# Delta-rule attention layer followed by a top-two mixture-of-experts feed-forward layer

A Trainium2 kernel in raw Bass, and a series of changes to it. Each change is traced through the code, then its result is given.

`ffn` walks `NB` = 16 blocks of `TB` = 512 tokens and runs eight experts per block, while the next block's routing is prepared in between; `attention` runs a pipeline of steps whose body takes up to four stages `f`, `g`, `t` and `s`. Each engine has its own instruction stream, and counted semaphores such as `up_done`, `ts_ready` and `prod_read` order the streams. In `ffn` the matmul operands are split into a rounded high part and a low remainder, and the products high·high, high·low and low·high are summed in PSUM. In `ffn` the buffer `tr` holds in turn the transposed activations, the gate logits and the transposed scales, and `up` has two expert slots. In `attention` the list `PRODUCTS` builds a block inverse by doubling the block edge from 16 to 32 to 64, through `tp`, `tu` and `tt`.

## The inputs

The reference program's inputs, by name, type and shape:

~~~text
L0_attn_x: float32 [2, 4096, 256]
L0_attn_Wq: float32 [256, 256]
L0_attn_Wk: float32 [256, 256]
L0_attn_Wv: float32 [256, 256]
L0_attn_Wb: float32 [256, 4]
L0_attn_conv_q_w: float32 [256, 1, 4]
L0_attn_conv_k_w: float32 [256, 1, 4]
L0_attn_conv_v_w: float32 [256, 1, 4]
L0_attn_rms_w: float32 [64]
L0_attn_Wo: float32 [256, 256]
L0_ffn_gate_w: float32 [256, 8]
L0_ffn_w1: float32 [8, 256, 128]
L0_ffn_w2: float32 [8, 128, 256]
L0_ffn_w3: float32 [8, 256, 128]
~~~

## The kernel

This version passes the check below. Parts that the changes do not touch are left out, as marked.

~~~python
from contextlib import ExitStack
from types import SimpleNamespace
import concourse.bass as bass
from concourse import mybir
P = 128
B, L, DM = 2, 4096, 256
NT = B * L // P
KC = DM // P
E, HF = 8, 128
TPB = 4
TB = TPB * P
H, D, KW = 4, 64, 4
PR = H // 2
NB = NT // TPB
EPS = 1e-5
F32 = mybir.dt.float32
F32R = mybir.dt.float32r
ALU = mybir.AluOpType
ACT = mybir.ActivationFunctionType
AX = mybir.AxisListType
def wait(eng, sem, value):
    if not (isinstance(value, int) and value <= 0):
        eng.wait_ge(sem, value)
def pass_by(eng, passed):
    eng.sem_inc(passed, 1)
def blocks_of(eng, body, count):
    body(0, 0, 0)
    body(0, 1, 1)
    with eng.Fori(1, count // 2 - 1) as i:
        body(i, 0, None)
        body(i, 1, None)
    body(count // 2 - 1, 0, count - 2)
    body(count // 2 - 1, 1, count - 1)
def allocate_weights(ctx, nc):
    def sb(n, shape, dt=F32):
        return ctx.enter_context(nc.sbuf_tensor(n, shape, dt))
    return SimpleNamespace(
        w1s=sb("w1s", [P, 2, KC, E, HF], F32R), w3s=sb("w3s", [P, 2, KC, E, HF], F32R),
        w2s=sb("w2s", [P, 2, E, DM], F32R), gws=sb("gws", [P, 2, KC, E], F32R),
        wqkv=sb("wqkv", [P, 2, KC, 3, DM], F32R), wbs=sb("wbs", [P, 2, KC, H], F32R),
        wos=sb("wos", [P, 2, PR, DM], F32R), taps=sb("taps", [P, 3, PR, KW]),
        ident=sb("ident", [P, P]))
def ffn(nc, name, src, dst, s_dram, kept, fresh=None):
    ctx = ExitStack()
    with ctx:
        def sb(n, shape, dt=F32):
            return ctx.enter_context(nc.sbuf_tensor(f"{name}_{n}", shape, dt))
        def sem(n):
            return ctx.enter_context(nc.semaphore(f"{name}_{n}"))
        w1s, w3s, w2s, gws, ident = kept.w1s, kept.w3s, kept.w2s, kept.gws, kept.ident
        if fresh:
            stage = sb("stage", [P, 2, E * DM])
            gstage = sb("gstage", [P, KC, E])
            astage = stage[:, 1].rearrange("p (j c d) -> p j c d", j=4, c=KC)
            bstage = sb("bstage", [P, KC, H])
            rms2 = sb("rms2", [P, 1])
        mhalf = sb("mhalf", [P, TPB])
        xin = sb("xin", [P, 2, TPB, DM])
        stats = sb("stats", [P, TPB, 6])
        mv = sb("mv", [P, TPB, 2])
        var_eps = sb("var_eps", [P, TPB])
        rstd = sb("rstd", [P, TPB])
        xn = sb("xn", [P, TPB, DM])
        xhi = sb("xhi", [P, 2, KC, TB], F32R)
        xlo = sb("xlo", [P, 2, KC, TB], F32R)
        lgT = sb("lgT", [E, TB])
        lmax = sb("lmax", [P, TPB])
        lsub = sb("lsub", [P, TPB, E])
        lexp = sb("lexp", [P, TPB, E])
        lsum = sb("lsum", [P, TPB])
        linv = sb("linv", [P, TPB])
        score = sb("score", [P, TPB, 2 * E])
        top = sb("top", [P, TPB, 8])
        rest = sb("rest", [P, TPB, 2 * E])
        scale = sb("scale", [P, TPB, E])
        scT = sb("scT", [E, TB])
        scB = sb("scB", [P, 2, E, TB])
        ts = sb("ts", [P, 2, 2, TB])
        sil = sb("sil", [P, 2, TB])
        hid = sb("hid", [P, 2, TB])
        hhi = sb("hhi", [P, 4, TB], F32R)
        hlo = sb("hlo", [P, 4, TB], F32R)
        xres = sb("xres", [P, TPB, DM])
        def pt(n, shape):
            return ctx.enter_context(nc.psum_tensor(f"{name}_{n}", shape, F32))
# ... lines 86 to 88 left out
        if fresh:
            s_w = [sem(f"w_loaded{j}") for j in range(2)]
            w_hi, w_lo, id_set, attn_loaded, attn_scaled, attn_hi, attn_lo = (sem(n) for n in (
                "w_hi", "w_lo", "id_set", "attn_loaded", "attn_scaled", "attn_hi", "attn_lo"))
        consts = sem("consts")
        passed = sem("passed")
        x_loaded = [sem(f"x_loaded{j}") for j in range(2)]
        res_loaded = sem("res_loaded")
        stats_ready = sem("stats_ready")
        stats_part = sem("stats_part")
        rstd_part = sem("rstd_part")
        rstd_ready = sem("rstd_ready")
        xn_ready = sem("xn_ready")
        xT_done = sem("xT_done")
        xhi_ready = sem("xhi_ready")
        xlo_ready = sem("xlo_ready")
        lgT_done = sem("lgT_done")
        lgT_copied = sem("lgT_copied")
        lg_done = sem("lg_done")
        lsub_ready = sem("lsub_ready")
        lexp_ready = sem("lexp_ready")
        chain = sem("route_chain")
        scale_ready = sem("scale_ready")
        scT_done = sem("scT_done")
        scT_copied = sem("scT_copied")
        sc_stored = sem("sc_stored")
        scB_loaded = [sem(f"scB_loaded{j}") for j in range(2)]
        up_done = sem("up_done")
        ts_ready = sem("ts_ready")
        sil_ready = sem("sil_ready")
        hid_ready = sem("hid_ready")
        hhi_ready = sem("hhi_ready")
# ... lines 121 to 124 left out
        CH = 7
# ... lines 126 to 128 left out
        sets = [] if not fresh else [(fresh.w1.rearrange("e (c p) h -> p c e h", p=P), w1s),
                (fresh.w3.rearrange("e (c p) h -> p c e h", p=P), w3s),
                (fresh.w2.rearrange("e h d -> h e d"), w2s)]
        def flat(w, part):
            a = w[:, part]
            return a.rearrange("p c e h -> p (c e h)") if len(a.shape) == 4 else a.rearrange("p e d -> p (e d)")
# ... lines 135 to 138 left out
        def _(sp):
            def load_x(m, i, c):
                wait(sp, xn_ready, m - 1)
                sp.dma_start(xin[:, c % 2], x_v[m]).then_inc(x_loaded[c % 2], 16)
# ... lines 143 to 157 left out
            def load_attention_weights():
                sp.wait_ge(w_lo, 3)
                for j, w in enumerate((fresh.wk, fresh.wv, fresh.wq, fresh.wo)):
                    sp.dma_start(astage[:, j], w.rearrange("(c p) n -> p c n", p=P)).then_inc(attn_loaded, 16)
                sp.dma_start(bstage[:], fresh.wb.rearrange("(c p) n -> p c n", p=P)).then_inc(attn_loaded, 16)
                for j, w in enumerate((fresh.ck, fresh.cv, fresh.cq)):
                    sp.dma_start(kept.taps[:, j], w.rearrange("(r p) o k -> p r (o k)", p=P)).then_inc(attn_loaded, 16)
# ... lines 165 to 167 left out
            if fresh:
                sp.dma_start(gstage[:], fresh.gate_w.rearrange("(c p) e -> p c e", p=P)).then_inc(s_w[0], 16)
            load_x(0, 0, 0)
            load_x(1, 0, 1)
# ... lines 172 to 184 left out
            def body(i, c, n):
                n = 2 * i + c if n is None else n
                if not (isinstance(n, int) and n == 0):
                    store(n - 1)
                    load_res(n)
                if not (isinstance(n, int) and n + 2 >= NB):
                    load_x(n + 2, i, c + 2)
                if not (isinstance(n, int) and n + 1 >= NB):
                    spread(n + 1, c + 1)
                if fresh and isinstance(n, int) and n == 0:
                    load_attention_weights()
# ... lines 196 to 199 left out
        def _(pe):
            TERMS = [(0, 0), (0, 1), (1, 0)]
            def transposes(m):
                pe.wait_ge(xn_ready, m + 1)
                wait(pe, scT_copied, m)
                for j in range(TPB):
                    for q in range(KC):
                        last = pe.transpose(tr[:, q, j * P:(j + 1) * P], xn[:, j, q * P:(q + 1) * P], ident[:])
                last.then_inc(xT_done, 1)
            def logits(m, c):
                pe.wait_ge(xhi_ready, m + 1)
                pe.wait_ge(xlo_ready, m + 1)
                for k, (a, b) in enumerate(TERMS):
                    for q in range(KC):
                        last = pe.matmul(tr[0:E, 0, :], gws[:, a, q, :], (xhi, xlo)[b][:, c % 2, q, :],
                                         start=(k == 0 and q == 0), stop=(k == 2 and q == KC - 1))
                last.then_inc(lgT_done, 1)
            def logits_back(m):
                pe.wait_ge(lgT_copied, m + 1)
                pass_by(pe, passed)
                for j in range(TPB):
                    last = pe.transpose(tr[:, 1, j * E:(j + 1) * E], lgT[:, j * P:(j + 1) * P], ident[0:E, 0:E])
                last.then_inc(lg_done, 1)
            def scales_up(m):
                pe.wait_ge(scale_ready, m + 1)
                for j in range(TPB):
                    last = pe.transpose(tr[0:E, 0, j * P:(j + 1) * P], scale[:, j, :], ident[:])
                last.then_inc(scT_done, 1)
            def expert_up(n, c, k):
                g = E * n + k
                if k == 0:
                    pe.wait_ge(xhi_ready, n + 1)
                    pe.wait_ge(xlo_ready, n + 1)
                wait(pe, ts_ready, g - 1)
                for o, w in enumerate((w1s, w3s)):
                    for t, (a, b) in enumerate(TERMS):
                        for q in range(KC):
                            last = pe.matmul(up[:, k % 2, o, :], w[:, a, q, k, :], (xhi, xlo)[b][:, c % 2, q, :],
                                             start=(t == 0 and q == 0), stop=(t == 2 and q == KC - 1))
                last.then_inc(up_done, 1)
            def expert_down(n, k):
                g = E * n + k
                pe.wait_ge(hhi_ready, g + 1)
                pe.wait_ge(hlo_ready, g + 1)
                if k == 0:
                    wait(pe, y_read, n)
                for j in range(TPB):
                    for t, (a, b) in enumerate(TERMS):
                        last = pe.matmul(yb[:, j, :], (hhi, hlo)[b][:, k % 4, j * P:(j + 1) * P], w2s[:, a, k, :],
                                         start=(k == 0 and t == 0 and j % 2 == 0),
                                         stop=(k == E - 1 and t == 2), skip_group_check=True)
                last.then_inc(down_done, 1)
            if fresh:
                pe.wait_ge(id_set, 2)
            transposes(0)
            if fresh:
                pe.wait_ge(w_hi, 1)
                pe.wait_ge(w_lo, 1)
            logits(0, 0)
            logits_back(0)
            scales_up(0)
            if fresh:
                pe.wait_ge(w_hi, 4)
                pe.wait_ge(w_lo, 4)
            def body(i, c, n):
                n = 2 * i + c if n is None else n
                first, last = isinstance(n, int) and n == 0, isinstance(n, int) and n + 1 >= NB
                for k in range(E):
                    if k == 3 and not last:
                        logits_back(n + 1)
                    expert_up(n, c, k)
                    if k >= 2:
                        expert_down(n, k - 2)
                    elif not first:
                        expert_down(n - 1, E + k - 2)
                    if not last:
                        if k == 0:
                            transposes(n + 1)
                        if k == 1:
                            logits(n + 1, c + 1)
                        if k == 5:
                            scales_up(n + 1)
            blocks_of(pe, body, NB)
            expert_down(NB - 1, E - 2)
            expert_down(NB - 1, E - 1)
        @block.vector
        def _(dve):
# ... lines 287 to 297 left out
            def normalize(m, c):
                dve.wait_ge(rstd_ready, m + 1)
                wait(dve, xT_done, m)
                for j in range(TPB):
                    last = dve.tensor_scalar(xn[:, j, :], xin[:, c % 2, j, :], mv[:, j, 0:1], rstd[:, j:j + 1],
                                             ALU.subtract, ALU.mult)
                last.then_inc(xn_ready, 1)
            def low_part(m, c):
                dve.wait_ge(xhi_ready, m + 1)
                wait(dve, up_done, E * (m - 1))
                dve.tensor_tensor(xlo[:, c % 2], tr[:], xhi[:, c % 2].bitcast(F32), ALU.subtract).then_inc(xlo_ready, 1)
            def logits_copy(m):
                dve.wait_ge(lgT_done, m + 1)
                wait(dve, lg_done, m)
                dve.tensor_copy(lgT[:], tr[0:E, 0, :]).then_inc(lgT_copied, 1)
            def minus_max(m):
                dve.wait_ge(lg_done, m + 1)
                lg = tr[:, 1, 0:TPB * E].rearrange("p (j e) -> p j e", e=E)
                dve.tensor_reduce(lmax[:], lg, AX.X, ALU.max).then_inc(chain, 1)
                dve.wait_ge(chain, CH * m + 1)
                wait(dve, lexp_ready, m)
                dve.tensor_tensor(lsub[:], lg, lmax[:].unsqueeze(2).broadcast_to([P, TPB, E]), ALU.subtract)\
                   .then_inc(lsub_ready, 1)
            def top_two(m):
                dve.wait_ge(lexp_ready, m + 1)
                dve.tensor_reduce(lsum[:], lexp[:], AX.X, ALU.add).then_inc(chain, 1)
                dve.wait_ge(chain, CH * m + 2)
                dve.reciprocal(linv[:], lsum[:]).then_inc(chain, 1)
                dve.wait_ge(chain, CH * m + 3)
                dve.tensor_tensor(score[:, :, 0:E], lexp[:], linv[:].unsqueeze(2).broadcast_to([P, TPB, E]),
                                  ALU.mult).then_inc(chain, 1)
                dve.wait_ge(chain, CH * m + 4)
                pass_by(dve, passed)
                for j in range(TPB):
                    last = dve.max(top[:, j, :], score[:, j, 0:E])
                last.then_inc(chain, 1)
                dve.wait_ge(chain, CH * m + 5)
                dve.memset(top[:, :, 2:8], -1.0).then_inc(chain, 1)
                dve.wait_ge(chain, CH * m + 6)
                pass_by(dve, passed)
                for j in range(TPB):
                    last = dve.match_replace(rest[:, j, :], top[:, j, :], score[:, j, :], 0.0)
                last.then_inc(chain, 1)
                dve.wait_ge(chain, CH * m + 7)
                wait(dve, scT_done, m)
                dve.tensor_tensor(scale[:], score[:, :, 0:E], rest[:, :, 0:E], ALU.subtract).then_inc(scale_ready, 1)
            def scales_copy(m):
                dve.wait_ge(scT_done, m + 1)
                wait(dve, sc_stored, 16 * m)
                dve.tensor_copy(scT[:], tr[0:E, 0, :]).then_inc(scT_copied, 1)
            def scaled(n, c, k):
                g = E * n + k
# ... lines 350 to 352 left out
                wait(dve, hid_ready, g - 1)
                s = scB[:, c % 2, k, :].unsqueeze(1).broadcast_to([P, 2, TB])
                dve.tensor_tensor(ts[:, k % 2], up[:, k % 2], s, ALU.mult).then_inc(ts_ready, 1)
            def hidden(n, k):
                g = E * n + k
                dve.wait_ge(sil_ready, g + 1)
                dve.wait_ge(ts_ready, g + 1)
                wait(dve, hlo_ready, g - 1)
                dve.tensor_tensor(hid[:, k % 2], ts[:, k % 2, 1], sil[:, k % 2], ALU.mult).then_inc(hid_ready, 1)
            def residual(n):
                dve.wait_ge(down_done, E * (n + 1))
                dve.wait_ge(res_loaded, 16 * (n + 1))
                dve.scalar_tensor_tensor(xres[:], yb[:], 0.5, xres[:], ALU.mult, ALU.add).then_inc(y_read, 1)
            def split_weights(k):
                if not fresh:
                    return
                dve.wait_ge(w_hi, k + 1)
                hi, lo = (gws[:, 0], gws[:, 1]) if k == 0 else (flat(sets[k - 1][1], 0), flat(sets[k - 1][1], 1))
                raw = gstage[:] if k == 0 else stage[:, (k - 1) % 2]
                dve.tensor_tensor(lo, raw, hi.bitcast(F32), ALU.subtract).then_inc(w_lo, 1)
            def split_attention_weights(k):
                if k == 2:
                    dve.wait_ge(attn_loaded, 16 * 10)
                    dve.tensor_scalar(astage[:, 3], astage[:, 3], rms2[:, 0:1], None, ALU.mult).then_inc(attn_scaled, 1)
                else:
                    dve.wait_ge(attn_hi, k - 2)
                    hi, lo, raw = attention_sets[k - 3]
                    dve.tensor_tensor(lo, raw, hi.bitcast(F32), ALU.subtract).then_inc(attn_lo, 1)
            dve.memset(score[:], -1.0).then_inc(consts, 1)
            split_weights(0)
# ... lines 383 to 395 left out
            def body(i, c, n):
                n = 2 * i + c if n is None else n
                first, last = isinstance(n, int) and n == 0, isinstance(n, int) and n + 1 >= NB
                for k in range(E):
                    if k > 0:
                        hidden(n, k - 1)
                    elif not first:
                        hidden(n - 1, E - 1)
                    scaled(n, c, k)
                    if k == 1 and not first:
                        residual(n - 1)
                    if not last:
                        if k == 0:
                            low_part(n + 1, c + 1)
                        if k == 1:
                            logits_copy(n + 1)
                        if k == 3:
                            minus_max(n + 1)
                        if k == 4:
                            top_two(n + 1)
                        if k == 6:
                            scales_copy(n + 1)
                    if fresh and isinstance(n, int) and n == 1 and k >= 2:
                        split_attention_weights(k)
                    if not (isinstance(n, int) and n + 2 >= NB):
                        if k == 5:
                            ln_stats(n + 2, c + 2, i)
                        if k == 7:
                            normalize(n + 2, c + 2)
# ... lines 425 to 428 left out
        def _(act):
            def high_part(m, c):
                act.wait_ge(xT_done, m + 1)
                wait(act, up_done, E * (m - 1))
                act.activation(xhi[:, c % 2], tr[:], ACT.Copy).then_inc(xhi_ready, 1)
            def exps(m):
                act.wait_ge(lsub_ready, m + 1)
                act.activation(lexp[:], lsub[:], ACT.Exp).then_inc(lexp_ready, 1)
            def silu(n, k):
                g = E * n + k
                act.wait_ge(ts_ready, g + 1)
                wait(act, hid_ready, g - 1)
                act.activation(sil[:, k % 2], ts[:, k % 2, 0], ACT.Silu).then_inc(sil_ready, 1)
            def high_hidden(n, k):
                g = E * n + k
                act.wait_ge(hid_ready, g + 1)
                wait(act, down_done, g - 3)
                act.activation(hhi[:, k % 4], hid[:, k % 2], ACT.Copy).then_inc(hhi_ready, 1)
            def round_weights(k):
                if not fresh:
                    return
                if k == 0:
                    act.wait_ge(s_w[0], 16)
                    act.activation(gws[:, 0], gstage[:], ACT.Copy).then_inc(w_hi, 1)
                    return
                act.wait_ge(s_w[1], (32, 64, 80)[k - 1])
                act.activation(flat(sets[k - 1][1], 0), stage[:, (k - 1) % 2], ACT.Copy).then_inc(w_hi, 1)
            def round_attention_weights(k):
                act.wait_ge(attn_loaded, 16 * 10)
                act.wait_ge(attn_scaled, 1)
                hi, _, raw = attention_sets[k - 3]
                act.activation(hi, raw, ACT.Copy).then_inc(attn_hi, 1)
            round_weights(0)
            high_part(0, 0)
            round_weights(1)
            exps(0)
            round_weights(2)
            round_weights(3)
            def body(i, c, n):
                n = 2 * i + c if n is None else n
                first, last = isinstance(n, int) and n == 0, isinstance(n, int) and n + 1 >= NB
                for k in range(E):
                    if k > 0:
                        high_hidden(n, k - 1)
                    elif not first:
                        high_hidden(n - 1, E - 1)
                    silu(n, k)
                    if not last:
                        if k == 0:
                            high_part(n + 1, c + 1)
                        if k == 3:
                            exps(n + 1)
                    if fresh and isinstance(n, int) and n == 1 and k >= 3:
                        round_attention_weights(k)
# ... lines 483 to 485 left out
        def _(pool):
            pool.memset(mhalf[:], -0.5).then_inc(rstd_part, 1)
            if fresh:
                pool.memset(ident[:], 0.0).then_inc(id_set, 1)
                pool.wait_ge(id_set, 1)
                pool.affine_select(out=ident[:], in_=ident[:], compare_op=ALU.not_equal, fill=1.0, base=0,
                                   pattern=[[-1, P]], channel_multiplier=1).then_inc(id_set, 1)
            def inverse_std(m):
                pool.wait_ge(stats_ready, m + 1)
                wait(pool, xn_ready, m)
                pass_by(pool, passed)
                pool.tensor_scalar(var_eps[:], mv[:, :, 1], EPS, None, ALU.add).then_inc(rstd_part, 1)
                pool.wait_ge(rstd_part, m + 2)
                pool.tensor_tensor(rstd[:], var_eps[:], mhalf[:], ALU.pow).then_inc(rstd_ready, 1)
# ... lines 500 to 507 left out
            def body(i, c, n):
                n = 2 * i + c if n is None else n
                first, last = isinstance(n, int) and n == 0, isinstance(n, int) and n + 1 >= NB
                if not first:
                    low_hidden(n - 1, E - 1)
                for k in range(1, E):
                    low_hidden(n, k - 1)
                    if k == 6 and not (isinstance(n, int) and n + 2 >= NB):
                        inverse_std(n + 2)
            blocks_of(pool, body, NB)
            low_hidden(NB - 1, E - 1)
def attention(nc, name, src, dst, n_dram, t_dram, kept):
    ctx = ExitStack()
    NS = L // P
    SB = 16
    NBK = P // SB
    BP = NBK * 2 * H
    PRODUCTS = [(16, "X"), (16, "U"), (16, "T"), (32, "X"), (32, "U"), (32, "T"), (64, "X"), (64, "U")]
    NP = len(PRODUCTS)
    NQ = 10
    T0 = NQ - NP
    with ctx:
        def sb(n, shape, dt=F32):
            return ctx.enter_context(nc.sbuf_tensor(f"{name}_{n}", shape, dt))
        def sem(n):
            return ctx.enter_context(nc.semaphore(f"{name}_{n}"))
        def sems(n, k):
            return [sem(f"{n}{j}") for j in range(k)]
# ... lines 536 to 587 left out
        def pt(n, shape):
            return ctx.enter_context(nc.psum_tensor(f"{name}_{n}", shape, F32))
# ... lines 590 to 617 left out
        TERMS = [(0, 0), (0, 1), (1, 0)]
        SOLVE = 2 * SB - 2
        def after(f):
            m, par, turn = f
            return m + 1, (par + 1) % 4, turn + par % 2
# ... lines 623 to 671 left out
            def body(f, g, t, s):
                if g:
                    spread_blocks(g)
                if f and not (isinstance(f[0], int) and f[0] + 1 >= NS):
                    load_x(after(f))
                if s:
                    m = s[0]
                    hold(stored, 16 * m)
                    sp.dma_start(xres[:], x_v[m]).then_inc(res_loaded, 16)
                if g:
                    take_blocks(g)
                if s:
                    hold(y_read, m + 1)
                    sp.dma_start(o_v[m], xres[:]).then_inc(stored, 16)
                if g:
                    collect_inverses(g)
# ... lines 688 to 691 left out
        def _(pe):
# ... lines 693 to 720 left out
            def beta_rows(f):
                m = f[0]
                project(fr[0:H, 1, 0:2 * P], wbs, slice(0, H), True).then_inc(beta_done, 1)
            def beta_turn(f):
                m = f[0]
# ... lines 726 to 758 left out
            def product(t, q):
                m, par, _ = t
                if q == 0:
                    pe.wait_ge(tb_ready, 16 * NBK * (m + 1))
                edge, kind = PRODUCTS[q]
                for s in range(2):
                    wait(pe, prod_read[s], NP * m + q)
                    if q == 0:
                        pe.wait_ge(gram_read[s], min(PR * (m + 2), PR * NS) if isinstance(m, int) else PR * (m + 2))
                    for h in range(H):
                        n, half = nn[:, par % 2, s, h, :], slice(P // 2, P)
                        out = tp[:, s, h * P:(h + 1) * P]
                        if (edge, kind) == (16, "T"):
                            last = pe.transpose(out, tu[:, s, h, :], ident[:])
                            continue
                        if edge == 16:
                            a, b = {"X": (n, tb[:, 1, s, h, :]), "U": (tb[:, 0, s, h, :], xt[:, s, h, :])}[kind]
                        elif edge == 32:
                            a, b = {"X": (n, tu[:, s, h, :]), "U": (tt[:, s, h, :], x32[:, s, h, :]),
                                    "T": (x32[:, s, h, 0:64], tt[:, s, h, 0:64])}[kind]
                        else:
                            a, b = {"X": (n[:, 0:64], tu[:, s, h, half]), "U": (tt[:, s, h, 0:64], x64[:, s, h, :])}[kind]
                        if (edge, kind) == (32, "T") or edge == 64:
                            out = tp[0:64, s, h * 64:(h + 1) * 64]
                        last = pe.matmul(out, a, b, start=(h == 0), stop=True, skip_group_check=True)
                    last.then_inc(prod_done[s], 1)
            def state_in(st):
                m, par, _ = st
                for s in range(2):
                    pe.wait_ge(s_ready[s], m + 1)
                    for r in range(PR):
                        last = pe.matmul(sc[:, s, r * P:(r + 1) * P], kq[:, par, r, s, 0, :], state[:, s, r, :],
                                         start=(r == 0), stop=True, skip_group_check=True)
                    last.then_inc(ks_done[s], 1)
            def out_in(st):
                m, par, _ = st
                wait(pe, y_read, m)
                for s in range(2):
                    for r in range(PR):
                        pe.matmul(ob[:, s * DM + r * P:s * DM + (r + 1) * P], kq[:, par, r, s, 1, :],
                                  state[:, s, r, :], start=(s == 0 and r == 0), stop=False, skip_group_check=True)
            def mids(st):
# ... lines 801 to 847 left out
            def body(f, g, t, s):
                for q in range(NQ):
                    if s and q == 0:
                        state_in(s)
                    if g and q == 0 and isinstance(g[0], int) and g[0] == 0:
                        pe.wait_ge(masks, 1)
                        pe.wait_ge(zeroed, 5)
                    if g and q < PR:
                        gram(g, q)
                    if f:
                        if q == 0:
                            x_turn(f)
                        if q == 2:
                            qkv(f, 1)
                        if q == 9:
                            turn_back(f)
                    if t and q >= T0:
                        product(t, q - T0)
                    if s:
                        if q == 0:
                            out_in(s)
                        if q == 1:
                            mids(s)
                        if q == 3:
                            outputs(s)
                        if q == 5:
                            state_out(s)
                        if q == 6:
                            out_turn(s)
                        if q == 8:
                            out_project(s)
                    if f:
                        if q == 1:
                            qkv(f, 0)
                            beta_rows(f)
                        if q == 4:
                            qkv(f, 2)
                        if q == 6:
                            beta_turn(f)
            steps_of(pe, body)
        @block.vector
        def _(dve):
# ... lines 890 to 908 left out
            def x_low(f):
                m = f[0]
                dve.wait_ge(xhi_ready, m + 1)
                dve.tensor_tensor(xlo[:].rearrange("p c t -> p (c t)"), fr[:, 0, :],
                                  xhi[:].rearrange("p c t -> p (c t)").bitcast(F32), ALU.subtract).then_inc(xlo_ready, 1)
            def history(f):
                m = f[0]
# ... lines 916 to 930 left out
            def betas(f):
# ... lines 932 to 934 left out
                dve.tensor_scalar(beta[:].rearrange("p s h -> p (s h)"), fr[:, 0, 0:2 * H], 0.5, 0.5, ALU.mult,
                                  ALU.add).then_inc(beta_ready, 1)
            def norms(f):
                m, par, _ = f
# ... lines 939 to 941 left out
                dve.tensor_reduce(ss[:, par].rearrange("p s j h -> p (s j h)"),
                                  sq[:].rearrange("p s j (h d) -> p (s j h) d", d=D), AX.X, ALU.add).then_inc(ss_ready, 1)
                dve.wait_ge(ss_ready, m + 1)
                dve.reciprocal(rk[:], ss[:, par, :, 0, :]).then_inc(rk_ready, 1)
# ... lines 946 to 962 left out
            def product_out(t, q):
                m, par, _ = t
                edge, kind = PRODUCTS[q]
                for s in range(2):
# ... lines 967 to 982 left out
                    else:
                        dve.tensor_tensor(tu[:, s], tb[:, 1, s], prod, ALU.subtract).then_inc(prod_read[s], 1)
            def scale_inverse(t):
                m, par, _ = t
# ... lines 987 to 1007 left out
            def out_norm(st):
# ... lines 1009 to 1011 left out
                dve.tensor_reduce(oms[:].rearrange("p s h -> p (s h)"),
                                  on[:].rearrange("p s (h d) -> p (s h) d", d=D), AX.X, ALU.add).then_inc(oms_ready, 1)
            def out_scale(st):
                m = st[0]
# ... lines 1016 to 1027 left out
            def residual(st):
# ... lines 1029 to 1031 left out
                dve.tensor_tensor(xres[:].rearrange("p s d -> p (s d)"), ob[:], xres[:].rearrange("p s d -> p (s d)"),
                                  ALU.add).then_inc(y_read, 1)
            norm_stats((0, 0, 0))
            norm_in((0, 0, 0))
# ... lines 1036 to 1042 left out
            def body(f, g, t, s):
                more = f and not (isinstance(f[0], int) and f[0] + 1 >= NS)
                for q in range(NQ):
                    if s and q == 0:
                        remainder(s)
                    if g and q < PR:
                        gram_out(g, q)
                    if f and q == 0:
                        x_low(f)
                        history(f)
                    if s and q == 8:
                        residual(s)
                    if t and q >= T0:
                        product_out(t, q - T0)
                    if s:
                        if q == 4:
                            out_norm(s)
                        if q == 5:
                            state_add(s)
                            out_scale(s)
                        if q == 6:
                            out_low(s)
                    if f:
                        if q == 1:
                            conv(f, 0, 1)
                        if q == 2:
                            conv(f, 0, 2, 3)
                        if q == 3:
                            conv(f, 1, 1, 2)
                        if q == 4:
                            conv(f, 1, 3)
                        if q == 5:
                            conv(f, 2, 1, 2)
                        if q == 6:
                            conv(f, 2, 3)
                            betas(f)
                    if more and q == 4:
                        norm_stats(after(f))
                    if t and q == 7:
                        scale_inverse(t)
                    if more and q == 7:
                        norm_in(after(f))
                    if f and q == 9:
                        norms(f)
            steps_of(dve, body)
        @block.scalar
        def _(act):
            def x_high(f):
                m = f[0]
                act.wait_ge(xT_done, m + 1)
                wait(act, qkv_done, 3 * m)
                act.activation(xhi[:].rearrange("p c t -> p (c t)"), fr[:, 0, :], ACT.Copy).then_inc(xhi_ready, 1)
            def raw_out(f, j):
                m = f[0]
                act.wait_ge(qkv_done, 3 * m + j + 1)
                act.wait_ge(hist_ready, m + 1)
                act.activation(raw[:, j].rearrange("p r s t -> p (r s) t")[:, :, KW - 1:],
                               fr[:, (2, 0, 1)[j], :].rearrange("p (g t) -> p g t", t=P), ACT.Copy).then_inc(raw_ready, 1)
            def tap0(f, j):
                m = f[0]
# ... lines 1103 to 1108 left out
            def beta_tanh(f):
                m = f[0]
                act.wait_ge(beta_done, m + 1)
                wait(act, bT_done, m)
                act.activation(bth[:], fr[0:H, 1, 0:2 * P], ACT.Tanh, scale=0.5).then_inc(bth_ready, 1)
            def silus(f, j):
                m, par, _ = f
# ... lines 1116 to 1127 left out
            def squares(f):
# ... lines 1129 to 1132 left out
                wait(act, ds_done[1], m - 3)
                act.activation(ktok[:, par], fr[:, 1:3, 0:DM], ACT.Copy).then_inc(ktok_ready, 1)
                act.wait_ge(turned, 2 * (m + 1))
                wait(act, vn_ready, m)
                act.activation(vtok[:], fr[:, 0, :], ACT.Copy).then_inc(vtok_ready, 1)
            def product_out(t, q):
                m = t[0]
                edge, kind = PRODUCTS[q]
                w = P // 4
                for s in range(2):
                    act.wait_ge(prod_done[s], NP * m + q + 1)
                    if edge == 16:
                        last = act.activation(tt[:, s].rearrange("p h t -> p (h t)"), tp[:, s, :], ACT.Copy)
                    elif edge == 32 and kind != "T":
                        prod = tp[:, s, :].rearrange("p (h t) -> p h t", t=P)
                        for b in range(2):
                            rows, cols = slice(2 * b * w, (2 * b + 1) * w), slice((2 * b + 1) * w, (2 * b + 2) * w)
                            last = act.activation((x32 if kind == "X" else tu)[rows, s, :, cols], prod[rows, :, cols],
                                                  ACT.Copy, scale=(1.0 if kind == "X" else -1.0))
                    else:
                        half = tp[:, s, 0:2 * P].rearrange("p (h t) -> p h t", h=H)
                        if edge == 32:
                            last = act.activation(tt[w:2 * w, s, :, 0:w], half[w:2 * w, :, 0:w], ACT.Copy, scale=-1.0)
                        else:
                            last = act.activation(x64[0:2 * w, s], half[0:2 * w], ACT.Copy)
                    last.then_inc(prod_read[s], 1)
            def mid_out(st):
                m = st[0]
                for s in range(2):
                    act.wait_ge(mid_done[s], m + 1)
                    mm = mid[:, s].rearrange("p h (g d) -> p (h g) d", d=D).rearrange("p (r g) d -> p r g d", r=PR)
                    pp = sc[:, s, :].rearrange("p (r g d) -> p r g d", r=PR, d=D)
                    act.activation(mm[:, :, 0:4:3, :], pp[:, :, 0:4:3, :], ACT.Copy).then_inc(mid_ready[s], 1)
            def out_squares(st):
                m = st[0]
# ... lines 1168 to 1170 left out
            def out_high(st):
                m = st[0]
                act.wait_ge(oT_done, m + 1)
                wait(act, y_done, m)
                act.activation(othi[:].rearrange("p r s t -> p (r s t)"), ob[:], ACT.Copy).then_inc(othi_ready, 1)
            act.wait_ge(masks, 1)
            def body(f, g, t, s):
                for q in range(NQ):
                    if f and q == 0:
                        x_high(f)
                    if s:
                        if q == 1:
                            mid_out(s)
                    if t and q - T0 in (2, 3, 4, 5, 6):
                        product_out(t, q - T0)
                    if s:
                        if q == 3:
                            out_squares(s)
                        if q == 6:
                            out_high(s)
                    if f:
                        if q == 1:
                            raw_out(f, 0)
                            beta_tanh(f)
                            tap0(f, 0)
                        if q == 2:
                            raw_out(f, 1)
                            tap0(f, 1)
                        if q == 4:
                            raw_out(f, 2)
                            tap0(f, 2)
                        if q == 5:
                            silus(f, 0)
                        if q == 7:
                            silus(f, 1)
                        if q == 8:
                            silus(f, 2)
                        if q == 9:
                            squares(f)
            steps_of(act, body)
        @block.gpsimd
        def _(pool):
# ... lines 1213 to 1220 left out
            def inverse_std(m):
                pool.wait_ge(stats_ready, m + 1)
                wait(pool, xn_ready, m)
                pass_by(pool, passed)
                pool.tensor_scalar(var_eps[:], mv[:, :, 1], EPS, None, ALU.add).then_inc(rstd_part, 1)
                pool.wait_ge(rstd_part, m + 1)
                pool.tensor_tensor(rstd[:], var_eps[:], powers[:, 1, 0:2], ALU.pow).then_inc(rstd_ready, 1)
# ... lines 1228 to 1245 left out
            def key_norms(f):
# ... lines 1247 to 1249 left out
                pool.tensor_tensor(kn[:], ss[:, par, :, 0, :], powers[:, 0, :].rearrange("p (s h) -> p s h", s=2),
                                   ALU.pow).then_inc(kn_ready, 1)
            def invert_blocks(g, first, end):
                m = g[0]
                n, v = small, inv[:, 0]
                if first == 1:
                    pool.wait_ge(blocks_in, 16 * (m + 1))
                    wait(pool, inv_out, 32 * m)
                    pool.tensor_tensor(v, eye[:], n[:], ALU.subtract).then_inc(solve_step, 1)
                for j in range(first, end):
                    k = SB - 1 - j
                    pool.wait_ge(solve_step, SOLVE * m + 2 * j - 1)
                    pool.tensor_tensor(term[:, 0:k, 0:j], n[:, j + 1:, j:j + 1].broadcast_to([BP, k, j]),
                                       v[:, j:j + 1, 0:j].broadcast_to([BP, k, j]), ALU.mult).then_inc(solve_step, 1)
                    pool.wait_ge(solve_step, SOLVE * m + 2 * j)
                    pool.tensor_tensor(v[:, j + 1:, 0:j], v[:, j + 1:, 0:j], term[:, 0:k, 0:j], ALU.subtract)\
# ... lines 1266 to 1281 left out
            def out_factor(st):
# ... lines 1283 to 1285 left out
                pass_by(pool, passed)
                pool.tensor_scalar(ovar[:], oms[:], 1.0 / D, None, ALU.mult).then_inc(ovar_part, 1)
                pool.tensor_scalar(oeps[:], ss[:, par, :, 1, :], D * EPS, None, ALU.mult).then_inc(ovar_part, 1)
                pool.wait_ge(ovar_part, 2 * m + 2)
                pool.tensor_tensor(osum[:], ovar[:], oeps[:], ALU.add).then_inc(osum_ready, 1)
                pool.wait_ge(osum_ready, m + 1)
                wait(pool, on_ready, m)
                pool.tensor_tensor(og[:], osum[:], powers[:, 1, :].rearrange("p (s h) -> p s h", s=2),
                                   ALU.pow).then_inc(og_ready, 1)
            def body(f, g, t, s):
                if g:
                    invert_blocks(g, 1, SB // 2 - 2)
                if s:
                    out_factor(s)
                if f and not (isinstance(f[0], int) and f[0] + 1 >= NS):
                    inverse_std(f[0] + 1)
                if g:
                    invert_blocks(g, SB // 2 - 2, SB - 1)
                if f:
                    key_norms(f)
                    values(f)
            steps_of(pool, body)
def build(nc, x, wq, wk, wv, wb, cq, ck, cv, rms_w, wo, gate_w, w1, w2, w3, out):
    def dram(n, shape):
        return nc.dram_tensor(n, shape, F32, kind="Internal").ap()
# ... lines 1311 to 1320 left out
_INS = ["L0_attn_x", "L0_attn_Wq", "L0_attn_Wk", "L0_attn_Wv", "L0_attn_Wb", "L0_attn_conv_q_w", "L0_attn_conv_k_w",
        "L0_attn_conv_v_w", "L0_attn_rms_w", "L0_attn_Wo", "L0_ffn_gate_w", "L0_ffn_w1", "L0_ffn_w2", "L0_ffn_w3"]
_OUTS = [((B, L, DM), "float32")]
def kernel(**inputs):
# ... lines 1325 to 1330 left out
    for name in _INS:
        a = _np.ascontiguousarray(inputs[name])
        arrays[f"in_{name}_dram"] = a
        args.append(nc.dram_tensor(f"in_{name}_dram", a.shape, _mybir.dt.from_np(a.dtype), kind="ExternalInput").ap())
    for i, (shape, dtype) in enumerate(_OUTS):
        dt = _mybir.dt.from_np(_np.dtype(dtype))
        args.append(nc.dram_tensor(f"out_{i}_dram", shape, dt, kind="ExternalOutput").ap())
# ... lines 1338 to 1341 left out
~~~

## The check

Each version is built for the chip and then run in the instruction-level simulator with its race detector on. The run must end, and the outputs must be finite and agree with the reference within bounds. A version can fail by a data race (a PSUM bank conflict among them), a semaphore race, a deadlock, NaN or inf, wrong values, a read of memory that it has not written, or a refusal by the build. The simulator fills memory that was never written with NaN and refuses most reads of bytes that still belong to an earlier tile.

## Change 1, to the kernel above

~~~diff
--- before.py
+++ after.py
@@ -105,6 +105,7 @@
         lgT_done = sem("lgT_done")
         lgT_copied = sem("lgT_copied")
         lg_done = sem("lg_done")
+        lg_ready = sem("lg_ready")
         lsub_ready = sem("lsub_ready")
         lexp_ready = sem("lexp_ready")
         chain = sem("route_chain")
@@ -209,10 +210,10 @@
             def logits(m, c):
                 pe.wait_ge(xhi_ready, m + 1)
                 pe.wait_ge(xlo_ready, m + 1)
-                for k, (a, b) in enumerate(TERMS):
-                    for q in range(KC):
-                        last = pe.matmul(tr[0:E, 0, :], gws[:, a, q, :], (xhi, xlo)[b][:, c % 2, q, :],
-                                         start=(k == 0 and q == 0), stop=(k == 2 and q == KC - 1))
+                gw = gws[:].rearrange("p c a e -> p c (a e)")
+                for k, (x, q, rows) in enumerate([(xhi, 0, 2 * E), (xlo, 0, E), (xlo, 1, E), (xhi, 1, 2 * E)]):
+                    last = pe.matmul(tr[0:rows, 0, :], gw[:, q, 0:rows], x[:, c % 2, q, :], start=(k == 0),
+                                     stop=(k == 3), skip_group_check=True)
                 last.then_inc(lgT_done, 1)
             def logits_back(m):
                 pe.wait_ge(lgT_copied, m + 1)
~~~

The change rewrites `logits` as four matmuls, two of them writing `2 * E` rows of `tr` from a rearranged `gws`, and declares a semaphore `lg_ready`. Two things are to be checked: whether the products left in rows `E` to `2 * E` of `tr` reach the logits that `minus_max` reads, and whether `gw[:, q, 0:rows]` selects the high and low gate weights of chunk `q`.

With `E` = 8, the matmuls k = 0 and k = 3 write rows 0 to 15 of `tr[:, 0, :]`. `logits_copy` copies `tr[0:E, 0, :]` into `lgT`, declared `[E, TB]`, and `logits_back` transposes those eight rows for `minus_max`. Rows 8 to 15 therefore never reach the logits, and the diff gives `lg_ready` no increment and no wait.

`gws` is declared `[P, 2, KC, E]`: `round_weights` writes the high part to `gws[:, 0]` and `split_weights` the low part to `gws[:, 1]`. In `"p c a e -> p c (a e)"` the axis `c` is thus the part and `a` the chunk. Both have length 2, so the shapes agree, yet `gw[:, q, 0:rows]` is part `q`, chunk 0 and then chunk 1.

Rows 0 to 7 sum high0·xhi0, high0·xlo0, low0·xlo1 and low0·xhi1. The main product high1·xhi1 is nowhere, not even in the dropped rows. This fault comes first, in the matmuls, before the copy that drops rows. Chunk 1, half of the 256 features, reaches the logits only through low0, the small remainder of chunk 0's weights, so wrong experts and scales are chosen.

Verdict: it gives wrong values.

Result: the version gave wrong values.

~~~text
output 0 (2, 4096, 256): relative error 1.031e+00 (under 2e-2 is asked for); farthest at (1, 1471, 57): 16.742855072021484 for -22.742082595825195
~~~

## Change 2, to the kernel above

~~~diff
--- before.py
+++ after.py
@@ -36,7 +36,7 @@
         return ctx.enter_context(nc.sbuf_tensor(n, shape, dt))
     return SimpleNamespace(
         w1s=sb("w1s", [P, 2, KC, E, HF], F32R), w3s=sb("w3s", [P, 2, KC, E, HF], F32R),
-        w2s=sb("w2s", [P, 2, E, DM], F32R), gws=sb("gws", [P, 2, KC, E], F32R),
+        w2s=sb("w2s", [P, 2, E, DM], F32R), gws=sb("gws", [P, KC, 2, E], F32R),
         wqkv=sb("wqkv", [P, 2, KC, 3, DM], F32R), wbs=sb("wbs", [P, 2, KC, H], F32R),
         wos=sb("wos", [P, 2, PR, DM], F32R), taps=sb("taps", [P, 3, PR, KW]),
         ident=sb("ident", [P, P]))
@@ -63,7 +63,8 @@
         xn = sb("xn", [P, TPB, DM])
         xhi = sb("xhi", [P, 2, KC, TB], F32R)
         xlo = sb("xlo", [P, 2, KC, TB], F32R)
-        lgT = sb("lgT", [E, TB])
+        lgT = sb("lgT", [2 * E, TB])
+        lg = sb("lg", [P, TPB, E])
         lmax = sb("lmax", [P, TPB])
         lsub = sb("lsub", [P, TPB, E])
         lexp = sb("lexp", [P, TPB, E])
@@ -105,6 +106,7 @@
         lgT_done = sem("lgT_done")
         lgT_copied = sem("lgT_copied")
         lg_done = sem("lg_done")
+        lg_ready = sem("lg_ready")
         lsub_ready = sem("lsub_ready")
         lexp_ready = sem("lexp_ready")
         chain = sem("route_chain")
@@ -209,16 +211,17 @@
             def logits(m, c):
                 pe.wait_ge(xhi_ready, m + 1)
                 pe.wait_ge(xlo_ready, m + 1)
-                for k, (a, b) in enumerate(TERMS):
-                    for q in range(KC):
-                        last = pe.matmul(tr[0:E, 0, :], gws[:, a, q, :], (xhi, xlo)[b][:, c % 2, q, :],
-                                         start=(k == 0 and q == 0), stop=(k == 2 and q == KC - 1))
+                gw = gws[:].rearrange("p c a e -> p c (a e)")
+                for k, (x, q, rows) in enumerate([(xhi, 0, 2 * E), (xlo, 0, E), (xlo, 1, E), (xhi, 1, 2 * E)]):
+                    last = pe.matmul(tr[0:rows, 0, :], gw[:, q, 0:rows], x[:, c % 2, q, :], start=(k == 0),
+                                     stop=(k == 3), skip_group_check=True)
                 last.then_inc(lgT_done, 1)
             def logits_back(m):
                 pe.wait_ge(lgT_copied, m + 1)
                 pass_by(pe, passed)
                 for j in range(TPB):
-                    last = pe.transpose(tr[:, 1, j * E:(j + 1) * E], lgT[:, j * P:(j + 1) * P], ident[0:E, 0:E])
+                    last = pe.transpose(tr[:, 1, 2 * j * E:2 * (j + 1) * E], lgT[:, j * P:(j + 1) * P],
+                                        ident[0:2 * E, 0:2 * E])
                 last.then_inc(lg_done, 1)
             def scales_up(m):
                 pe.wait_ge(scale_ready, m + 1)
@@ -257,17 +260,22 @@
                 pe.wait_ge(w_lo, 1)
             logits(0, 0)
             logits_back(0)
-            scales_up(0)
             if fresh:
+                scales_up(0)
                 pe.wait_ge(w_hi, 4)
                 pe.wait_ge(w_lo, 4)
+            for k in range(2):
+                expert_up(0, 0, k)
+            if not fresh:
+                scales_up(0)
             def body(i, c, n):
                 n = 2 * i + c if n is None else n
                 first, last = isinstance(n, int) and n == 0, isinstance(n, int) and n + 1 >= NB
                 for k in range(E):
                     if k == 3 and not last:
                         logits_back(n + 1)
-                    expert_up(n, c, k)
+                    if not (first and k < 2):
+                        expert_up(n, c, k)
                     if k >= 2:
                         expert_down(n, k - 2)
                     elif not first:
@@ -309,14 +317,16 @@
             def logits_copy(m):
                 dve.wait_ge(lgT_done, m + 1)
                 wait(dve, lg_done, m)
-                dve.tensor_copy(lgT[:], tr[0:E, 0, :]).then_inc(lgT_copied, 1)
+                dve.tensor_copy(lgT[:], tr[0:2 * E, 0, :]).then_inc(lgT_copied, 1)
             def minus_max(m):
                 dve.wait_ge(lg_done, m + 1)
-                lg = tr[:, 1, 0:TPB * E].rearrange("p (j e) -> p j e", e=E)
-                dve.tensor_reduce(lmax[:], lg, AX.X, ALU.max).then_inc(chain, 1)
+                parts = tr[:, 1, 0:2 * TPB * E].rearrange("p (j a e) -> p j a e", a=2, e=E)
+                dve.tensor_reduce(lg[:], parts.rearrange("p j a e -> p j e a"), AX.X, ALU.add).then_inc(lg_ready, 1)
+                dve.wait_ge(lg_ready, m + 1)
+                dve.tensor_reduce(lmax[:], lg[:], AX.X, ALU.max).then_inc(chain, 1)
                 dve.wait_ge(chain, CH * m + 1)
                 wait(dve, lexp_ready, m)
-                dve.tensor_tensor(lsub[:], lg, lmax[:].unsqueeze(2).broadcast_to([P, TPB, E]), ALU.subtract)\
+                dve.tensor_tensor(lsub[:], lg[:], lmax[:].unsqueeze(2).broadcast_to([P, TPB, E]), ALU.subtract)\
                    .then_inc(lsub_ready, 1)
             def top_two(m):
                 dve.wait_ge(lexp_ready, m + 1)
@@ -367,7 +377,7 @@
                 if not fresh:
                     return
                 dve.wait_ge(w_hi, k + 1)
-                hi, lo = (gws[:, 0], gws[:, 1]) if k == 0 else (flat(sets[k - 1][1], 0), flat(sets[k - 1][1], 1))
+                hi, lo = (gws[:, :, 0], gws[:, :, 1]) if k == 0 else (flat(sets[k - 1][1], 0), flat(sets[k - 1][1], 1))
                 raw = gstage[:] if k == 0 else stage[:, (k - 1) % 2]
                 dve.tensor_tensor(lo, raw, hi.bitcast(F32), ALU.subtract).then_inc(w_lo, 1)
             def split_attention_weights(k):
@@ -449,7 +459,7 @@
                     return
                 if k == 0:
                     act.wait_ge(s_w[0], 16)
-                    act.activation(gws[:, 0], gstage[:], ACT.Copy).then_inc(w_hi, 1)
+                    act.activation(gws[:, :, 0], gstage[:], ACT.Copy).then_inc(w_hi, 1)
                     return
                 act.wait_ge(s_w[1], (32, 64, 80)[k - 1])
                 act.activation(flat(sets[k - 1][1], 0), stage[:, (k - 1) % 2], ACT.Copy).then_inc(w_hi, 1)
~~~

The change computes gate logits as two row groups that `minus_max` adds into `lg`, reorders `gws` to suit, and issues block 0's first two `expert_up` calls before the loop. Two things are to be checked: whether the hoisted `expert_up` calls and `scales_up(0)` can all proceed in their new order, and whether the four matmuls in `logits` put every term once in `tr[0:2 * E, 0, :]`.

For block 0, `expert_up` with k = 0 and 1 calls `wait(pe, ts_ready, g - 1)` with -1 and 0, which `wait` skips, and its `xhi_ready` and `xlo_ready` waits were met in `logits(0, 0)`. The calls fill the two slots `up[:, k % 2]`. With `fresh`, `scales_up(0)` precedes the `w_hi` and `w_lo` waits; otherwise it follows two calls that wait for nothing more. It needs `scale_ready` from `top_two(0)`, whose chain starts at `lg_done`, already issued by `logits_back(0)`. The body skips exactly these two calls when `first`, so `up_done` still gets eight increments, and k = 2 waits for `ts_ready` 1.

`gws` is `[P, KC, 2, E]`, written through `gws[:, :, 0]` and `gws[:, :, 1]`, so `gw[:, q]` is chunk `q`'s high then low columns. Rows 0 to 7 collect high0·xhi0, high0·xlo0, high1·xlo1, high1·xhi1; rows 8 to 15 collect low0·xhi0 and low1·xhi1. The k = 0 matmul starts all 16 rows, in one quadrant, and the rest accumulate, as the Trainium skill's page "PSUM — Partial Sum Buffer" states. `minus_max` adds both groups, waiting on `lg_ready` before it reads `lg`.

Verdict: it passes the check.

Result: the version passed the check.

## Change 3, on top of change 2

~~~diff
--- before.py
+++ after.py
@@ -785,10 +785,13 @@
                             a, b = {"X": (n, tb[:, 1, s, h, :]), "U": (tb[:, 0, s, h, :], xt[:, s, h, :])}[kind]
                         elif edge == 32:
                             a, b = {"X": (n, tu[:, s, h, :]), "U": (tt[:, s, h, :], x32[:, s, h, :]),
-                                    "T": (x32[:, s, h, 0:64], tt[:, s, h, 0:64])}[kind]
+                                    "T": (None, None)}[kind]
                         else:
                             a, b = {"X": (n[:, 0:64], tu[:, s, h, half]), "U": (tt[:, s, h, 0:64], x64[:, s, h, :])}[kind]
-                        if (edge, kind) == (32, "T") or edge == 64:
+                        if (edge, kind) == (32, "T"):
+                            last = pe.transpose(tp[0:64, s, h * 64:(h + 1) * 64], tu[0:64, s, h, 0:64], ident[0:64, 0:64])
+                            continue
+                        if edge == 64:
                             out = tp[0:64, s, h * 64:(h + 1) * 64]
                         last = pe.matmul(out, a, b, start=(h == 0), stop=True, skip_group_check=True)
                     last.then_inc(prod_done[s], 1)
@@ -1162,7 +1165,7 @@
                     else:
                         half = tp[:, s, 0:2 * P].rearrange("p (h t) -> p h t", h=H)
                         if edge == 32:
-                            last = act.activation(tt[w:2 * w, s, :, 0:w], half[w:2 * w, :, 0:w], ACT.Copy, scale=-1.0)
+                            last = act.activation(tt[0:2 * w, s, :, 0:2 * w], half[0:2 * w], ACT.Copy)
                         else:
                             last = act.activation(x64[0:2 * w, s], half[0:2 * w], ACT.Copy)
                     last.then_inc(prod_read[s], 1)
~~~

The change replaces the `(32, "T")` matmul by a transpose of `tu[0:64, s, h, 0:64]` and copies the whole 64 by 64 result into `tt` unscaled. Two things are to be checked: whether the `prod_read` wait ensures that the `(32, "U")` blocks are in `tu` before the transpose, and whether the transposed `tu` equals, in every block and sign, the `tt` that `(64, "U")` needs.

`NP` is 8 and (32, "T") is product q = 5, so PE waits for `prod_read[s]` at 8m + 5. The fifth increment of the block belongs to (32, "U"), q = 4, where ScalarE copies two blocks into `tu` and increments on `last`, the second. The Trainium skill's page "PSUM — Partial Sum Buffer" calls that engine's queue strict FIFO, so the first copy, rows 0 to 31 and columns 32 to 63, precedes the increment. The transpose reads a complete `tu`.

(16, "T") set `tt` to the transpose of `tu`. Since then (32, "U") has changed, within `tu[0:64, s, h, 0:64]`, only that upper block, which received -1.0 times `tu`·`x32`. Transposing now repeats the two diagonal blocks and the upper block of `tt` unchanged. The lower block becomes the transpose of -`tu`·`x32`, which is -`x32`ᵀ·`tt`, the value that the version it starts from copied with `scale=-1.0`. The sign is already present.

Four transposes fill `tp[0:64, s, 0:256]`, all that `half[0:2 * w]` reads. ScalarE waits for `prod_done[s]` at 8m + 6, so PE's earlier reads of `tt` are over before the copy overwrites it.

Verdict: it passes the check.

Result: the version passed the check.

## Change 4, on top of change 2

~~~diff
--- before.py
+++ after.py
@@ -377,7 +377,7 @@
                 if not fresh:
                     return
                 dve.wait_ge(w_hi, k + 1)
-                hi, lo = (gws[:, :, 0], gws[:, :, 1]) if k == 0 else (flat(sets[k - 1][1], 0), flat(sets[k - 1][1], 1))
+                hi, lo = (gws[:, 0], gws[:, 1]) if k == 0 else (flat(sets[k - 1][1], 0), flat(sets[k - 1][1], 1))
                 raw = gstage[:] if k == 0 else stage[:, (k - 1) % 2]
                 dve.tensor_tensor(lo, raw, hi.bitcast(F32), ALU.subtract).then_inc(w_lo, 1)
             def split_attention_weights(k):
@@ -459,7 +459,7 @@
                     return
                 if k == 0:
                     act.wait_ge(s_w[0], 16)
-                    act.activation(gws[:, :, 0], gstage[:], ACT.Copy).then_inc(w_hi, 1)
+                    act.activation(gws[:, 0], gstage[:], ACT.Copy).then_inc(w_hi, 1)
                     return
                 act.wait_ge(s_w[1], (32, 64, 80)[k - 1])
                 act.activation(flat(sets[k - 1][1], 0), stage[:, (k - 1) % 2], ACT.Copy).then_inc(w_hi, 1)
~~~

The change makes `round_weights` and `split_weights` address the gate weights as `gws[:, 0]` and `gws[:, 1]`, leaving the buffer's shape and its reader alone. Two things are to be checked: whether `gw[:, q, 0:rows]` in `logits` finds chunk `q`'s high part followed by its low part, and whether `gws[:, 0]` and `gws[:, 1]` name the high and low parts in the shape `[P, KC, 2, E]`.

`gws` is `[P, KC, 2, E]`, and `gw` merges its last two axes into 16 columns. `logits` uses columns 0 to 7 of `gw[:, q]` against both `xhi` and `xlo` of chunk `q`, and columns 8 to 15 against `xhi` alone. The reader thus requires the high part at `gws[:, q, 0]` and the low part at `gws[:, q, 1]`.

In that shape `gws[:, 0]` fixes the chunk axis. `round_weights` copies `gstage`, `[P, KC, E]`, into it; as `KC` is 2, the shapes agree, and high0 lands at `gws[:, 0, 0]` and high1 at `gws[:, 0, 1]`. `split_weights` subtracts with the same indices and puts low0 and low1 at `gws[:, 1, 0]` and `gws[:, 1, 1]`.

The matmuls then leave high0·xhi0 + high0·xlo0 + low0·xlo1 + low0·xhi1 in rows 0 to 7, and high1·xhi0 + low1·xhi1 in rows 8 to 15. `minus_max` adds both groups. High1 meets chunk 0's activations, and high1·xhi1 is missing, so features 128 to 255 count only through small low parts. The softmax and top two work on wrong logits, and tokens get wrong experts and scales.

Verdict: it gives wrong values.

Result: the version gave wrong values.

~~~text
output 0 (2, 4096, 256): relative error 1.193e+00 (under 2e-2 is asked for); farthest at (0, 1549, 14): -13.046911239624023 for 27.41156005859375
~~~

## Change 5, on top of change 2

~~~diff
--- before.py
+++ after.py
@@ -211,10 +211,10 @@
             def logits(m, c):
                 pe.wait_ge(xhi_ready, m + 1)
                 pe.wait_ge(xlo_ready, m + 1)
-                gw = gws[:].rearrange("p c a e -> p c (a e)")
-                for k, (x, q, rows) in enumerate([(xhi, 0, 2 * E), (xlo, 0, E), (xlo, 1, E), (xhi, 1, 2 * E)]):
-                    last = pe.matmul(tr[0:rows, 0, :], gw[:, q, 0:rows], x[:, c % 2, q, :], start=(k == 0),
-                                     stop=(k == 3), skip_group_check=True)
+                for k, (a, b) in enumerate(TERMS):
+                    for q in range(KC):
+                        last = pe.matmul(tr[0:E, 0, :], gws[:, a, q, :], (xhi, xlo)[b][:, c % 2, q, :],
+                                         start=(k == 0 and q == 0), stop=(k == 2 and q == KC - 1))
                 last.then_inc(lgT_done, 1)
             def logits_back(m):
                 pe.wait_ge(lgT_copied, m + 1)
~~~

The change restores in `logits` the six matmuls over `TERMS` that write `tr[0:E, 0, :]`, leaving the `gws` layout and the later steps alone. Two things are to be checked: whether `gws[:, a, q, :]` selects part `a` of chunk `q` in the shape `[P, KC, 2, E]`, and whether rows `E` to `2 * E` of `tr` hold only logit terms when `logits_copy` reads them.

`round_weights` writes `gws[:, :, 0]` and `split_weights` writes `gws[:, :, 1]` in a buffer of shape `[P, KC, 2, E]`, so the second axis is the chunk and the third the part. The restored operand `gws[:, a, q, :]` puts the part `a` on the chunk axis and the chunk `q` on the part axis. Both have length 2, so every index is legal. The six products are high0·xhi0, low0·xhi1, high0·xlo0, low0·xlo1, high1·xhi0 and low1·xhi1. The main product high1·xhi1 is missing, and high1 multiplies the wrong chunk. This fault is met first, in the matmuls.

`transposes(m)` earlier filled all 128 rows of `tr[:, 0, :]` with chunk 0 of `xn`. The matmuls write rows 0 to 7 only; the Trainium skill's page "PSUM — Partial Sum Buffer" states that a group's first matmul clears bits and not data, so rows 8 to 15 keep features 8 to 15 of `xn`. `logits_copy` takes `tr[0:2 * E, 0, :]`, and `minus_max` adds feature 8 + e to the logit of expert e. That is a second fault. Both falsify the logits, so routing and the output are wrong.

Verdict: it gives wrong values.

Result: the version gave wrong values.

~~~text
output 0 (2, 4096, 256): relative error 1.194e+00 (under 2e-2 is asked for); farthest at (1, 3171, 37): -36.12005615234375 for 6.63901424407959
~~~
